# A change to a kernel

A Trainium2 kernel in raw Bass. Each change is traced through the code before it is run; then its result is given, and at the end why.

## The inputs

From the reference program:

~~~python
kernel_name = 'mk_flamingo_gated_d2_seqx_r8_72f58e'
~~~

The reference program's inputs, by name, type and shape:

~~~text
x: float32 [8, 128, 512]
ctx_4096: float32 [8, 128, 512]
mask_SxS2_bk0: bool [128, 128]
g_xattn: float32 [2]
g_ffn: float32 [2]
L0_ffn_lora_A: float32 [8, 16, 512]
L0_ffn_lora_B: float32 [8, 512, 16]
L0_ffn_W: float32 [512, 512]
L0_ffn_bias: float32 [512]
L0_ffn_lora_weights: float32 [8]
L1_xattn_w_q: float32 [512, 512]
L1_xattn_w_k: float32 [128, 512]
L1_xattn_w_v: float32 [128, 512]
L1_xattn_w_out: float32 [512, 512]
L1_ffn_A: float32 [64, 16, 512]
L1_ffn_B: float32 [64, 512, 16]
L1_ffn_Wr: float32 [64, 512]
~~~

## The kernel

This version passes the check below. Parts that the changes do not touch are left out, as marked.

~~~python
from contextlib import ExitStack
import numpy as np
import concourse.bass as bass
from concourse import mybir
F32 = mybir.dt.float32
BF16 = mybir.dt.bfloat16
F32R = mybir.dt.float32r
ALU = mybir.AluOpType
ACT = mybir.ActivationFunctionType
AX = mybir.AxisListType.X
B, S, D = 8, 128, 512
P = 128
C = D // P
PAIRS = B // 2
EPS = 1e-5
DELAYS = 9
TAKEN = -2.0 ** 127
STAND_IN = -1.5 * 2.0 ** 127
FILL = 7
HEADS, GROUPS, DH = 32, 8, 16
HPG = HEADS // GROUPS
PAIRS_G = GROUPS // 2
VW = DH + 1
SLOTS = (0, 1, 0), (0, 0, 1)
TOP_ROW = 3 * 32
STACK = TOP_ROW + 4
EXPERTS, TOPK, RANK = 64, 16, 16
KR = EXPERTS * RANK
KC = KR // P
MATS = ["FA", "FB2", "FC1", "FC2", "FO", "G1", "G2", "H1", "H2", "J1", "J2", "ID"]
# ... lines 31 to 33 left out
    re = r <= S // 2
# ... lines 35 to 59 left out
MATS = list(transform_matrices())
def flamingo_kernel(nc, x, ctx_in, mask, mask_t, gates, w_base, lora_a, lora_b, lora_w, bias, wq, wk, wv, wo,
                    moe_a, moe_b, w_router, mats, parity, out):
    with ExitStack() as st:
        def sb(name, shape, dt=F32):
            return st.enter_context(nc.sbuf_tensor(name, shape, dt))
        def sem(name):
            return st.enter_context(nc.semaphore(name))
        def sems(name):
            return [sem(f"{name}{u}") for u in (0, 1)]
        X = sb("X", [P, B, D])
# ... lines 71 to 76 left out
        par = sb("par", [P, 4])
        g_in = sb("g_in", [P, 4])
        tg = sb("tg", [P, 4])
        WQ = sb("WQ", [P, 2, C, D], F32R)
        WK = sb("WK", [P, 2, C, P], F32R)
        WV = sb("WV", [P, 2, C, P], F32R)
        WO = sb("WO", [P, 2, C, D], F32R)
# ... lines 84 to 86 left out
        ctx_s = sb("ctx_s", [P, 2, D])
        xn = sb("xn", [P, 2, D])
# ... lines 89 to 91 left out
        xT = sb("xT", [P, 2, 2, C, P], F32R)
        early = ExitStack()
        def sb1(name, shape, dt=F32):
            return early.enter_context(nc.sbuf_tensor(name, shape, dt))
        M = sb1("M", [P, len(MATS), S])
# ... lines 97 to 99 left out
        LA = sb1("LA", [P, D])
        LB = sb1("LB", [P, D])
        lw = sb1("lw", [P, 2])
        BI = sb1("BI", [P, D])
# ... lines 104 to 120 left out
        MA = sb("MA", [P, 2, C, KR], F32R)
        MB = sb("MB", [P, 2, KC, D], F32R)
        WR = sb("WR", [P, 2, C, EXPERTS], F32R)
        cT = sb("cT", [P, 2, 2, C, P], F32R)
        qp = sb("qp", [P, 2, 2, D], F32R)
        kp = sb("kp", [P, 2, 2, 2, S], F32R)
        kf = xn[:, :, 0:2 * S].rearrange("p u (e s) -> p u e s", e=2)
        qst = sb("qst", [P, 2, PAIRS_G, D], F32R)
        kst = sb("kst", [P, 2, PAIRS_G, 2, S], F32R)
        vx = sb("vx", [P, 2, GROUPS, VW])
        att, aT = xn, xT
        ET = sb("ET", [P, 4, HPG, S])
        mx = sb("mx", [P, 2, 2, PAIRS_G, HPG])
        mT = sb("mT", [HEADS, 2, 2, S], F32R)
# ... lines 135 to 137 left out
        rl = sb("rl", [P, 2, 2, EXPERTS])
        rt = sb("rt", [P, 2, 2, 8])
        re = sb("re", [P, 2, EXPERTS])
        rk = sb("rk", [P, 2, EXPERTS])
        G = sb("G", [P, 2, EXPERTS])
        rs = sb("rs", [P, 2, 4])
        bank = st.enter_context(nc.psum_tensor("bank", [P, 8, D], F32))
        x_in, ctx_ld = [sem(f"x_in{b}") for b in range(B)], sems("ctx_ld")
# ... lines 146 to 154 left out
        normed = [sem(f"normed{p}") for p in range(4)]
        x_new = [sems(f"x_new{p}_") for p in range(4)]
        b1_mm, b2_mm, a_mm, c1_mm = (sem(n) for n in ("b1_mm", "b2_mm", "a_mm", "c1_mm"))
        c2_mm, cT_mm = sems("c2_mm"), sems("cT_mm")
# ... lines 159 to 166 left out
        xT_mm = [sem(f"xT_mm{p}") for p in range(4)]
        xT_high = [sem(f"xT_high{p}") for p in range(4)]
        xT_low = [sem(f"xT_low{p}") for p in range(4)]
        y_mm = sem("y_mm")
        cT_high, cT_low, q_mm, q_high, q_low, kv_mm, k_set, k_high, k_low, v_set = (
            sem(n) for n in ("cT_high", "cT_low", "q_mm", "q_high", "q_low", "kv_mm", "k_set", "k_high", "k_low", "v_set"))
        ones_set = sem("ones_set")
        stacked, maxima_in = sems("stacked"), sems("maxima_in")
        score_mm, row_max, mT_mm, mT_high, mT_low = (sem(n) for n in ("score_mm", "row_max", "mT_mm", "mT_high", "mT_low"))
        less_mm, probs, av_mm = (sem(n) for n in ("less_mm", "probs", "av_mm"))
        inv_den, att_set, aT_mm, aT_high, aT_low, o_mm = (
            sem(n) for n in ("inv_den", "att_set", "aT_mm", "aT_high", "aT_low", "o_mm"))
# ... lines 179 to 185 left out
        N_ATTN = len(staged)
# ... lines 187 to 189 left out
        def raw_view(like):
            return raw[:, 0:like.shape[1] * like.shape[2]].rearrange("p (c n) -> p c n", c=like.shape[1])
        X_BANK, C_BANK, Q_BANK, K_BANK = (0, 4), (1, 7), (2, 0), (3, 1)
        SCORE_RING, LESS_RING, AV_BANK, SPARE = (4, 7, 2), (3, 0), (5, 6), 1
        block = st.enter_context(nc.Block())
        @block.sync
        def _(sp):
            for u in (0, 1):
                sp.sem_inc(cT_mm[u], 1)
                for p in range(4):
                    sp.sem_inc(x_new[p][u], 1)
            sp.dma_start(M[:], mats).then_inc(mats_in, 16)
            for u in (0, 1):
                sp.dma_start(ctx_s[:, u, :], ctx_in[u]).then_inc(ctx_ld[u], 16)
            for b in range(B):
                sp.dma_start(X[:, b, :], x[b]).then_inc(x_in[b], 16)
            sp.dma_start(raw_view(staged[0][0]), staged[0][0]).then_inc(raw_in, 16)
            with sp.Fori(0, PAIRS - 1) as i:
                for u in (0, 1):
                    sp.wait_ge(c2_mm[u], i + 1)
                    sp.dma_start(ctx_s[:, u, :], ctx_in[2 * i + u + 2]).then_inc(ctx_ld[u], 16)
            for n in range(1, N_ATTN):
                sp.wait_ge(raw_split, n)
                sp.dma_start(raw_view(staged[n][0]), staged[n][0]).then_inc(raw_in, 16)
            for n in range(N_ATTN, len(staged)):
                sp.wait_ge(raw_split, n)
                sp.dma_start(raw_view(staged[n][0]), staged[n][0]).then_inc(raw_in, 16)
            for u in (0, 1):
                sp.wait_ge(c2_mm[u], PAIRS)
            with sp.Fori(0, PAIRS) as i:
                for u in (0, 1):
                    sp.wait_ge(cT_mm[u], i + 1)
                    sp.dma_start(ctx_s[:, u, :], ctx_in[2 * i + u]).then_inc(ctx_ld[u], 16)
                for u in (0, 1):
                    b = 2 * i + u
                    sp.wait_ge(q_low, b + 1)
                    for slot, part in enumerate(SLOTS[0]):
                        for r in range(PAIRS_G):
                            sp.dma_start(qst[32 * slot:32 * slot + 32, u, r, :].bitcast(F32),
                                         qp[32 * r:32 * r + 32, u, part, :].bitcast(F32)).then_inc(stacked[u], 16)
                    sp.wait_ge(k_low, b + 1)
                    for slot, part in enumerate(SLOTS[1]):
                        for r in range(PAIRS_G):
                            sp.dma_start(kst[32 * slot:32 * slot + 32, u, r, :, :].bitcast(F32),
                                         kp[32 * r:32 * r + 32, u, part, :, :].bitcast(F32)).then_inc(stacked[u], 16)
                for u in (0, 1):
                    sp.wait_ge(mT_low, 2 * i + u + 1)
                    for e in (0, 1):
                        for part in (0, 1):
                            row = TOP_ROW + 2 * e + part
                            sp.dma_start(qst[row:row + 1, u, :, :].rearrange("p r (j n) -> p (r j) n", j=HPG).bitcast(F32),
                                         mT[16 * e:16 * e + 16, u, part, :].bitcast(F32)).then_inc(maxima_in[u], 16)
            with sp.Fori(0, PAIRS) as i:
                for u in (0, 1):
                    sp.wait_ge(x_new[3][u], i + 2)
                    sp.dma_start(out[2 * i + u], X[:, 2 * i + u, :]).then_inc(stored, 16)
            sp.wait_ge(stored, 16 * B)
# ... lines 247 to 255 left out
            def inverse_std(p, b, u):
                pool.wait_ge(stats_done[p], b + 1)
                pool.wait_ge(consts_set, 5)
                g.tensor_tensor(rstd[:, bass.ds(b, 1)], stats[:, b, 1:2], neg_half[:], ALU.pow).then_inc(rstd_done[p], 1)
# ... lines 260 to 303 left out
        def _(act):
# ... lines 305 to 317 left out
            def copy(dst, src):
                return a.activation(dst, src, ACT.Copy)
# ... lines 320 to 346 left out
            with act.Fori(0, PAIRS) as i:
                for u in (0, 1):
                    act.wait_ge(xT_mm[1], 2 * i + u + 1)
                    copy(xT[:, u, 0, :, :], bank[:, 4 * u, :]).then_inc(xT_high[1], 1)
            with act.Fori(0, PAIRS) as i:
                for u in (0, 1):
                    b = 2 * i + u
                    act.wait_ge(xT_mm[2], b + 1)
                    copy(xT[:, u, 0, :, :], bank[:, X_BANK[u], :]).then_inc(xT_high[2], 1)
                    act.wait_ge(cT_mm[u], i + 2)
                    copy(cT[:, u, 0, :, :], bank[:, C_BANK[u], :]).then_inc(cT_high, 1)
                for u in (0, 1):
                    b = 2 * i + u
                    act.wait_ge(q_mm, b + 1)
                    copy(qp[:, u, 0, :], bank[:, Q_BANK[u], :]).then_inc(q_high, 1)
                    act.wait_ge(k_set, 2 * b + 2)
                    copy(kp[:, u, 0, :, :], kf[:, u, :, :]).then_inc(k_high, 1)
                for u in (0, 1):
                    act.wait_ge(mT_mm, 2 * i + u + 1)
                    a.activation(mT[:, u, 0, :], bank[0:HEADS, SPARE, 0:S], ACT.Copy, scale=-1.0).then_inc(mT_high, 1)
                for u in (0, 1):
                    b = 2 * i + u
                    for n in range(GROUPS):
                        if n >= 4:
                            act.wait_ge(av_mm, GROUPS * b + n - 3)
                        act.wait_ge(less_mm, GROUPS * b + n + 1)
                        a.activation(ET[:, n % 4, :, :], bank[:, LESS_RING[n % 2], :], ACT.Exp,
                                     scale=DH ** -0.5).then_inc(probs, 1)
                        if u == 1 and n == 3:
                            act.wait_ge(aT_mm, b)
                            copy(aT[:, 0, 0, :, :], bank[:, SPARE, :]).then_inc(aT_high, 1)
                act.wait_ge(aT_mm, 2 * i + 2)
                copy(aT[:, 1, 0, :, :], bank[:, SPARE, :]).then_inc(aT_high, 1)
            with act.Fori(0, PAIRS) as i:
                for u in (0, 1):
# ... lines 382 to 394 left out
        def _(dve):
            v = nc.vector
            def settle():
                v.memset(tick[:], 0.0)
            def token_stats(p, b, u):
                settle()
                v.bn_stats(bn[:, u, :], X[:, b, :]).then_inc(bn_done[p], 1)
                dve.wait_ge(bn_done[p], b + 1)
                settle()
                v.bn_aggr(mv[:, u, :], bn[:, u, :]).then_inc(mv_done[p], 1)
                dve.wait_ge(mv_done[p], b + 1)
                v.tensor_tensor(stats[:, b, :], mv[:, u, :], zero_eps[:], ALU.add).then_inc(stats_done[p], 1)
            def low(dst, whole, high):
                return v.tensor_tensor(dst, whole, high.bitcast(F32), ALU.subtract)
            def normalise(p, b, u):
                dve.wait_ge(rstd_done[p], b + 1)
                v.tensor_scalar(xn[:, u, :], X[:, b, :], stats[:, b, 0:1], rstd[:, bass.ds(b, 1)],
                                ALU.subtract, ALU.mult).then_inc(normed[p], 1)
# ... lines 413 to 424 left out
            def correlation_products(b, u):
                k = 4 * u
                dve.wait_ge(a_mm, b + 1)
                dve.wait_ge(b1_out, b + 1)
                v.tensor_tensor(spec[u][0], bank[:, k + 2, :], B1s[u], ALU.mult).then_inc(corr_prod, 1)
                dve.wait_ge(b2_out, b + 1)
                v.tensor_tensor(spec[u][1], bank[:, k + 2, :], B2s[u], ALU.mult).then_inc(corr_prod, 1)
# ... lines 432 to 515 left out
            def attended(b, u, half):
                m = bank[:, AV_BANK[half], 0:4 * HPG * VW].rearrange("p (h w) -> p h w", w=VW)
                dve.wait_ge(av_mm, GROUPS * b + 4 * half + 4)
                v.reciprocal(iden[:, half, :], m[:, :, DH]).then_inc(inv_den, 1)
                dve.wait_ge(inv_den, 2 * b + half + 1)
                o = att[:, u, half * 256:(half + 1) * 256].rearrange("p (h w) -> p h w", w=DH)
                v.tensor_tensor(o, m[:, :, 0:DH], iden[:, half, :].unsqueeze(2).broadcast_to([P, 4 * HPG, DH]),
                                ALU.mult).then_inc(att_set, 1)
            def add_attention(i, u):
                b = 2 * i + u
                dve.wait_ge(aT_high, b + 1)
                low(aT[:, u, 1, :, :], bank[:, SPARE, :], aT[:, u, 0, :, :]).then_inc(aT_low, 1)
                dve.wait_ge(o_mm, b + 1)
                v.tensor_tensor(X[:, b, :], bank[:, SPARE, :], X[:, b, :], ALU.add).then_inc(x_new[2][u], 1)
                dve.wait_ge(x_new[2][u], i + 2)
                token_stats(3, b, u)
            with dve.Fori(0, PAIRS) as i:
                for u in (0, 1):
                    normalise(2, 2 * i + u, u)
                for u in (0, 1):
                    b = 2 * i + u
                    dve.wait_ge(xT_high[2], b + 1)
                    low(xT[:, u, 1, :, :], bank[:, X_BANK[u], :], xT[:, u, 0, :, :]).then_inc(xT_low[2], 1)
                    dve.wait_ge(cT_high, b + 1)
                    low(cT[:, u, 1, :, :], bank[:, C_BANK[u], :], cT[:, u, 0, :, :]).then_inc(cT_low, 1)
                for u in (0, 1):
                    b = 2 * i + u
                    dve.wait_ge(q_high, b + 1)
                    low(qp[:, u, 1, :], bank[:, Q_BANK[u], :], qp[:, u, 0, :]).then_inc(q_low, 1)
                    dve.wait_ge(kv_mm, b + 1)
                    for e in (0, 1):
                        v.tensor_scalar(kf[:, u, e, :], bank[:, K_BANK[u], 0:S], par[:, e:e + 1], None, ALU.mult).then_inc(k_set, 1)
                    v.tensor_copy(vx[:, u, :, 0:DH], bank[:, K_BANK[u], S:2 * S].rearrange("p (g w) -> p g w", w=DH)).then_inc(v_set, 1)
                    dve.wait_ge(k_high, b + 1)
                    low(kp[:, u, 1, :, :], kf[:, u, :, :], kp[:, u, 0, :, :]).then_inc(k_low, 1)
                for u in (0, 1):
                    b = 2 * i + u
                    for n in range(8):
                        half, r = n // 4, n % 4
                        dve.wait_ge(score_mm, 8 * b + n + 1)
                        v.reduce_max(mx[:, u, :, r, 2 * half:2 * half + 2].rearrange("p e j -> p j e"),
                                     bank[:, SCORE_RING[n % 3], :].rearrange("p (j e s) -> p j e s", j=2, e=2), AX).then_inc(row_max, 1)
                    dve.wait_ge(mT_high, b + 1)
                    v.scalar_tensor_tensor(mT[:, u, 1, :], bank[0:HEADS, SPARE, 0:S], -1.0, mT[:, u, 0, :].bitcast(F32),
                                           ALU.mult, ALU.subtract).then_inc(mT_low, 1)
                attended(2 * i, 0, 0)
                attended(2 * i, 0, 1)
                add_attention(i, 0)
                attended(2 * i + 1, 1, 0)
                attended(2 * i + 1, 1, 1)
                add_attention(i, 1)
            def choose_experts(b, u):
                s = bank[:, 4 * u + 1, 0:EXPERTS]
                dve.wait_ge(r_mm, b + 1)
                settle()
                v.max(rt[:, u, 0, :], s).then_inc(r_top, 1)
                dve.wait_ge(r_top, b + 1)
                v.tensor_scalar(rs[:, u, 0:1], rt[:, u, 0, 0:1], -1.0, None, ALU.mult).then_inc(r_neg, 1)
                v.match_replace(rl[:, u, 0, :], rt[:, u, 0, :], s, TAKEN).then_inc(r_less, 1)
                dve.wait_ge(r_less, b + 1)
                settle()
                v.max(rt[:, u, 1, :], rl[:, u, 0, :]).then_inc(r_top2, 1)
                dve.wait_ge(r_top2, b + 1)
                settle()
                v.match_replace(rl[:, u, 1, :], rt[:, u, 1, :], rl[:, u, 0, :], TAKEN).then_inc(r_less2, 1)
                dve.wait_ge(r_less2, b + 1)
                dve.wait_ge(r_exp, b + 1)
                v.scalar_tensor_tensor(rk[:, u, :], rl[:, u, 1, :], TAKEN, re[:, u, :],
                                       ALU.is_equal, ALU.mult).then_inc(r_kept, 1)
                dve.wait_ge(r_kept, b + 1)
                v.reduce_sum(rs[:, u, 1:2], rk[:, u, :], AX).then_inc(r_sum, 1)
                dve.wait_ge(r_sum, b + 1)
                v.reciprocal(rs[:, u, 2:3], rs[:, u, 1:2]).then_inc(r_inv, 1)
                dve.wait_ge(r_inv, b + 1)
                v.tensor_scalar(G[:, u, :], rk[:, u, :], rs[:, u, 2:3], None, ALU.mult).then_inc(gate_set, 1)
                dve.wait_ge(gate_set, b + 1)
                for q in (0, 1):
                    dve.wait_ge(h_mm, 2 * b + q + 1)
                    v.tensor_tensor(hg[u][:, 32 * q:32 * q + 32, :],
                                    bank[:, 4 * u + 2 + q, :].rearrange("p (k r) -> p k r", r=RANK),
                                    G[:, u, 32 * q:32 * q + 32].unsqueeze(2).broadcast_to([P, 32, RANK]),
                                    ALU.mult).then_inc(hg_set, 1)
# ... lines 598 to 614 left out
        def _(pe):
            t = nc.tensor
            def mm(o, l, r, start=True, stop=True):
                return t.matmul(o, l, r, start=start, stop=stop)
            def mm3(o, l, r, start=True, stop=True):
                mm(o, l[0], r[0], start, False)
                mm(o, l[0], r[1], False, False)
                return mm(o, l[1], r[0], False, stop)
            def transposes(o, src):
                for c in range(C):
                    last = t.transpose(o[:, c * P:(c + 1) * P], src[:, c * P:(c + 1) * P], ident)
                return last
# ... lines 627 to 689 left out
            def transposed_inputs(i, u):
                b = 2 * i + u
                pe.wait_ge(normed[2], b + 1)
                transposes(bank[:, X_BANK[u], :], xn[:, u, :]).then_inc(xT_mm[2], 1)
                pe.wait_ge(ctx_ld[u], 16 * i + 16 * PAIRS + 16)
                transposes(bank[:, C_BANK[u], :], ctx_s[:, u, :]).then_inc(cT_mm[u], 1)
            def projections(i, u):
                b = 2 * i + u
                x_parts = [[xT[:, u, w, c, :] for w in (0, 1)] for c in range(C)]
                c_parts = [[cT[:, u, w, c, :] for w in (0, 1)] for c in range(C)]
                pe.wait_ge(xT_low[2], b + 1)
                for j in range(HPG):
                    js = slice(j * P, (j + 1) * P)
                    for c in range(C):
                        last = mm3(bank[:, Q_BANK[u], js], [WQ[:, w, c, js] for w in (0, 1)], x_parts[c], c == 0, c == C - 1)
                last.then_inc(q_mm, 1)
                pe.wait_ge(cT_low, b + 1)
                for c in range(C):
                    mm3(bank[:, K_BANK[u], 0:P], [WK[:, w, c, :] for w in (0, 1)], c_parts[c], c == 0, c == C - 1)
                for c in range(C):
                    last = mm3(bank[:, K_BANK[u], P:2 * P], c_parts[c], [WV[:, w, c, :] for w in (0, 1)], c == 0, c == C - 1)
                last.then_inc(kv_mm, 1)
            def scores_for_max(i, u):
                b = 2 * i + u
                pe.wait_ge(stacked[u], 16 * 24 * i + 16 * 24)
                for n in range(8):
                    half, r = n // 4, n % 4
                    o = bank[:, SCORE_RING[n % 3], :]
                    if n >= 3:
                        pe.wait_ge(row_max, 8 * b + n - 2)
                    elif u == 1:
                        pe.wait_ge(row_max, 8 * b)
                    elif n == 0:
                        pe.wait_ge(xT_low[2], b + 2)
                    elif n == 1:
                        pe.wait_ge(cT_low, b + 2)
                    else:
                        pe.wait_ge(q_low, b + 1)
                    mm(o, ident_bf[:], never[:, 0, :].unsqueeze(1).broadcast_to([P, 4, S]), stop=False)
                    for jl in (0, 1):
                        j = 2 * half + jl
                        last = mm(o[:, jl * 256:(jl + 1) * 256], qst[0:TOP_ROW, u, r, j * P:(j + 1) * P],
                                  kst[0:TOP_ROW, u, r, :, :], False, jl == 1)
                    last.then_inc(score_mm, 1)
            def turned_maxima(i, u):
                b = 2 * i + u
                if u == 0:
                    pe.wait_ge(k_low, b + 2)
                    pe.wait_ge(v_set, b + 2)
                else:
                    pe.wait_ge(mT_low, b)
                pe.wait_ge(row_max, 8 * b + 8)
                t.transpose(bank[0:HEADS, SPARE, 0:S], mx[:, u, :, :, :].rearrange("p e r j -> p (e r j)"), ident).then_inc(mT_mm, 1)
            def scores_less_max(i, u, g):
                b = 2 * i + u
                o = bank[:, LESS_RING[g % 2], :]
                if g == 0:
                    pe.wait_ge(maxima_in[u], 64 * i + 64)
                if g >= 2:
                    pe.wait_ge(probs, GROUPS * b + g - 1)
                elif u == 1:
                    pe.wait_ge(probs, GROUPS * b)
                elif g == 0:
                    pe.wait_ge(v_set, b + 1)
                    pe.wait_ge(k_low, b + 1)
                else:
                    pe.wait_ge(q_low, b + 2)
                mm(o, ident_bf[:], never[:, 1, :].unsqueeze(1).broadcast_to([P, HPG, S]), stop=False)
                mm(o, kst[attn_rows, u, g // 2, g % 2, :], qst[attn_rows, u, g // 2, :], False, True).then_inc(less_mm, 1)
            def attend(i, u, g):
                b = 2 * i + u
                if g % 4 == 0:
                    if u == 1:
                        pe.wait_ge(att_set, 2 * b - 1 + g // 4)
                pe.wait_ge(probs, GROUPS * b + g + 1)
                for j in range(HPG):
                    at = (g % 4 * HPG + j) * VW
                    last = mm(bank[:, AV_BANK[g // 4], at:at + VW], ET[:, g % 4, j, :], vx[:, u, g, :])
                last.then_inc(av_mm, 1)
            def turned_attention(i, u):
                b = 2 * i + u
                pe.wait_ge(att_set, 2 * b + 2)
                if u == 0:
                    pe.wait_ge(mT_low, b + 2)
                else:
                    pe.wait_ge(x_new[2][0], i + 2)
                transposes(bank[:, SPARE, :], att[:, u, :]).then_inc(aT_mm, 1)
            def output_projection(i, u):
                b = 2 * i + u
                pe.wait_ge(aT_low, b + 1)
                for c in range(C):
                    last = mm3(bank[:, SPARE, :], [aT[:, u, w, c, :] for w in (0, 1)], [WO[:, w, c, :] for w in (0, 1)],
                               c == 0, c == C - 1)
                last.then_inc(o_mm, 1)
            with pe.Fori(0, PAIRS) as i:
                pe.wait_ge(x_new[2][1], i + 1)
                for u in (0, 1):
                    transposed_inputs(i, u)
                for u in (0, 1):
                    projections(i, u)
# ... lines 790 to 792 left out
                for u in (0, 1):
                    for g in range(GROUPS + 1):
                        if g < GROUPS:
                            scores_less_max(i, u, g)
                        if g > 0:
                            attend(i, u, g - 1)
                        if u == 1 and g == 2:
                            turned_attention(i, 0)
                        if u == 1 and g == 5:
                            output_projection(i, 0)
                turned_attention(i, 1)
                output_projection(i, 1)
            pe.wait_ge(raw_split, len(staged))
# ... lines 806 to 837 left out
def kernel(x, ctx_4096, mask_SxS2_bk0, g_xattn, g_ffn, L0_ffn_lora_A, L0_ffn_lora_B, L0_ffn_W, L0_ffn_bias,
# ... lines 839 to 842 left out
    def rows_by_chunk(w):
        return w.reshape(-1, P, w.shape[-1]).transpose(1, 0, 2)
# ... lines 845 to 867 left out
    for name, a in arrays.items():
        a = np.ascontiguousarray(a)
        ins[f"in_{name}"] = a
        args.append(nc.dram_tensor(f"in_{name}", a.shape, mybir.dt.from_np(a.dtype), kind="ExternalInput").ap())
    out = nc.dram_tensor("out", (B, S, D), F32, kind="ExternalOutput").ap()
# ... lines 873 to 876 left out
~~~

## The check

Each version is built for the chip and then run in the instruction-level simulator with its race detector on. The run must end, and the outputs must be finite and agree with the reference within bounds. A version can fail by a data race, a semaphore race, a deadlock, NaN or inf, wrong values, a read of memory that it has not written, or a refusal by the build. The simulator fills memory that was never written with NaN and refuses most reads of bytes that still belong to an earlier tile.

## Change 1, to the kernel above

~~~diff
--- before.py
+++ after.py
@@ -121,13 +121,14 @@
         MA = sb("MA", [P, 2, C, KR], F32R)
         MB = sb("MB", [P, 2, KC, D], F32R)
         WR = sb("WR", [P, 2, C, EXPERTS], F32R)
-        cT = sb("cT", [P, 2, 2, C, P], F32R)
-        qp = sb("qp", [P, 2, 2, D], F32R)
+        cT = sb("cT", [P, C, 2, 2, P], F32R)
+        qp = sb("qp", [P, 2, 2, HPG, S], F32R)
         kp = sb("kp", [P, 2, 2, 2, S], F32R)
-        kf = xn[:, :, 0:2 * S].rearrange("p u (e s) -> p u e s", e=2)
+        kf = sb("kf", [P, 2, 2, S])
         qst = sb("qst", [P, 2, PAIRS_G, D], F32R)
         kst = sb("kst", [P, 2, PAIRS_G, 2, S], F32R)
         vx = sb("vx", [P, 2, GROUPS, VW])
+        xT3 = xT.rearrange("p u w c n -> p (u w c n)").rearrange("p (c w u n) -> p c w u n", c=C, w=2, u=2)
         att, aT = xn, xT
         ET = sb("ET", [P, 4, HPG, S])
         mx = sb("mx", [P, 2, 2, PAIRS_G, HPG])
@@ -135,12 +136,12 @@
         iden = sb("iden", [P, 2, 4 * HPG])
         hg = [ET[:, 2 * u:2 * u + 2, :, :].rearrange("p a h (k r) -> p (a h k) r", r=RANK) for u in (0, 1)]
         hT = [qst[:, u, :, :].rearrange("p a (c n) -> p a c n", n=P).rearrange("p (w a) c n -> p w (a c) n", w=2) for u in (0, 1)]
-        rl = sb("rl", [P, 2, 2, EXPERTS])
-        rt = sb("rt", [P, 2, 2, 8])
-        re = sb("re", [P, 2, EXPERTS])
-        rk = sb("rk", [P, 2, EXPERTS])
-        G = sb("G", [P, 2, EXPERTS])
-        rs = sb("rs", [P, 2, 4])
+        rl = ctx_s[:, :, 0:2 * EXPERTS].rearrange("p u (k e) -> p u k e", k=2)
+        re, rk, G = (ctx_s[:, :, k * EXPERTS:(k + 1) * EXPERTS] for k in (2, 3, 4))
+        rt = ctx_s[:, :, 5 * EXPERTS:5 * EXPERTS + 16].rearrange("p u (k e) -> p u k e", k=2)
+        rs = ctx_s[:, :, 5 * EXPERTS + 16:5 * EXPERTS + 20]
+        q_turn = nc.dram_tensor("q_turn", (P, 2, 2, HPG * S), F32, kind="Internal").ap()
+        k_turn = nc.dram_tensor("k_turn", (P, 2, 2, 2 * S), F32, kind="Internal").ap()
         bank = st.enter_context(nc.psum_tensor("bank", [P, 8, D], F32))
         x_in, ctx_ld = [sem(f"x_in{b}") for b in range(B)], sems("ctx_ld")
         mats_in, gate_in, mask_in = sem("mats_in"), sem("gate_in"), sem("mask_in")
@@ -168,10 +169,11 @@
         xT_high = [sem(f"xT_high{p}") for p in range(4)]
         xT_low = [sem(f"xT_low{p}") for p in range(4)]
         y_mm = sem("y_mm")
-        cT_high, cT_low, q_mm, q_high, q_low, kv_mm, k_set, k_high, k_low, v_set = (
-            sem(n) for n in ("cT_high", "cT_low", "q_mm", "q_high", "q_low", "kv_mm", "k_set", "k_high", "k_low", "v_set"))
+        cT_high, cT_low, q_mm, q_high, q_low, k_mm, v_mm, k_set, k_high, k_low, v_set = (
+            sem(n) for n in ("cT_high", "cT_low", "q_mm", "q_high", "q_low", "k_mm", "v_mm", "k_set", "k_high", "k_low", "v_set"))
         ones_set = sem("ones_set")
         stacked, maxima_in = sems("stacked"), sems("maxima_in")
+        q_away, k_away = sem("q_away"), sem("k_away")
         score_mm, row_max, mT_mm, mT_high, mT_low = (sem(n) for n in ("score_mm", "row_max", "mT_mm", "mT_high", "mT_low"))
         less_mm, probs, av_mm = (sem(n) for n in ("less_mm", "probs", "av_mm"))
         inv_den, att_set, aT_mm, aT_high, aT_low, o_mm = (
@@ -189,13 +191,14 @@
         staged += [(moe_b[:, c0:c0 + 4, :], MB[:, :, c0:c0 + 4, :], 3, 2.0) for c0 in (0, 4)]
         def raw_view(like):
             return raw[:, 0:like.shape[1] * like.shape[2]].rearrange("p (c n) -> p c n", c=like.shape[1])
-        X_BANK, C_BANK, Q_BANK, K_BANK = (0, 4), (1, 7), (2, 0), (3, 1)
-        SCORE_RING, LESS_RING, AV_BANK, SPARE = (4, 7, 2), (3, 0), (5, 6), 1
+        RING, LESS_RING, AV_BANK, SPARE = (0, 1, 2), (3, 4), (5, 6), 7
+        STEPS = 2 * GROUPS
+        AHEAD = {0: ("x", 0), 1: ("x", 1), 2: ("c", 0), 4: ("c", 1), 6: ("q", 0), 9: ("q", 1), 11: ("k", 0), 13: ("v", 1)}
+        AHEAD_BANK = {("x", 0): 0, ("x", 1): 1, ("c", 0): 2, ("c", 1): 0, ("q", 0): 1, ("q", 1): 2, ("k", 0): 0, ("v", 1): 2}
         block = st.enter_context(nc.Block())
         @block.sync
         def _(sp):
             for u in (0, 1):
-                sp.sem_inc(cT_mm[u], 1)
                 for p in range(4):
                     sp.sem_inc(x_new[p][u], 1)
             sp.dma_start(M[:], mats).then_inc(mats_in, 16)
@@ -216,22 +219,25 @@
                 sp.dma_start(raw_view(staged[n][0]), staged[n][0]).then_inc(raw_in, 16)
             for u in (0, 1):
                 sp.wait_ge(c2_mm[u], PAIRS)
-            with sp.Fori(0, PAIRS) as i:
-                for u in (0, 1):
-                    sp.wait_ge(cT_mm[u], i + 1)
-                    sp.dma_start(ctx_s[:, u, :], ctx_in[2 * i + u]).then_inc(ctx_ld[u], 16)
-                for u in (0, 1):
-                    b = 2 * i + u
-                    sp.wait_ge(q_low, b + 1)
+                sp.dma_start(ctx_s[:, u, :], ctx_in[u]).then_inc(ctx_ld[u], 16)
+            def stack(pair, after_group):
+                sp.wait_ge(q_low, 2 * pair + 2)
+                sp.dma_start(q_turn, qp[:].rearrange("p w u j n -> p w u (j n)").bitcast(F32)).then_inc(q_away, 16)
+                sp.wait_ge(k_low, pair + 1)
+                sp.dma_start(k_turn, kp[:].rearrange("p w u e n -> p w u (e n)").bitcast(F32)).then_inc(k_away, 16)
+                sp.wait_ge(q_away, 16 * pair + 16)
+                for u in (0, 1):
+                    if after_group:
+                        after_group(u)
                     for slot, part in enumerate(SLOTS[0]):
-                        for r in range(PAIRS_G):
-                            sp.dma_start(qst[32 * slot:32 * slot + 32, u, r, :].bitcast(F32),
-                                         qp[32 * r:32 * r + 32, u, part, :].bitcast(F32)).then_inc(stacked[u], 16)
-                    sp.wait_ge(k_low, b + 1)
+                        sp.dma_start(qst[32 * slot:32 * slot + 32, u, :, :].bitcast(F32),
+                                     q_turn.rearrange("(r p) w u n -> w u p r n", p=32)[part, u]).then_inc(stacked[u], 16)
+                    if u == 0:
+                        sp.wait_ge(k_away, 16 * pair + 16)
                     for slot, part in enumerate(SLOTS[1]):
-                        for r in range(PAIRS_G):
-                            sp.dma_start(kst[32 * slot:32 * slot + 32, u, r, :, :].bitcast(F32),
-                                         kp[32 * r:32 * r + 32, u, part, :, :].bitcast(F32)).then_inc(stacked[u], 16)
+                        sp.dma_start(kst[32 * slot:32 * slot + 32, u, :, :, :].rearrange("p r e n -> p r (e n)").bitcast(F32),
+                                     k_turn.rearrange("(r p) w u n -> w u p r n", p=32)[part, u]).then_inc(stacked[u], 16)
+            def maxima(i):
                 for u in (0, 1):
                     sp.wait_ge(mT_low, 2 * i + u + 1)
                     for e in (0, 1):
@@ -239,6 +245,14 @@
                             row = TOP_ROW + 2 * e + part
                             sp.dma_start(qst[row:row + 1, u, :, :].rearrange("p r (j n) -> p (r j) n", j=HPG).bitcast(F32),
                                          mT[16 * e:16 * e + 16, u, part, :].bitcast(F32)).then_inc(maxima_in[u], 16)
+            stack(0, None)
+            with sp.Fori(0, PAIRS - 1) as i:
+                for u in (0, 1):
+                    sp.wait_ge(cT_mm[u], i + 1)
+                    sp.dma_start(ctx_s[:, u, :], ctx_in[2 * i + u + 2]).then_inc(ctx_ld[u], 16)
+                maxima(i)
+                stack(i + 1, lambda u: sp.wait_ge(less_mm, STEPS * i + GROUPS * (u + 1)))
+            maxima(PAIRS - 1)
             with sp.Fori(0, PAIRS) as i:
                 for u in (0, 1):
                     sp.wait_ge(x_new[3][u], i + 2)
@@ -348,35 +362,46 @@
                 for u in (0, 1):
                     act.wait_ge(xT_mm[1], 2 * i + u + 1)
                     copy(xT[:, u, 0, :, :], bank[:, 4 * u, :]).then_inc(xT_high[1], 1)
-            with act.Fori(0, PAIRS) as i:
-                for u in (0, 1):
-                    b = 2 * i + u
-                    act.wait_ge(xT_mm[2], b + 1)
-                    copy(xT[:, u, 0, :, :], bank[:, X_BANK[u], :]).then_inc(xT_high[2], 1)
-                    act.wait_ge(cT_mm[u], i + 2)
-                    copy(cT[:, u, 0, :, :], bank[:, C_BANK[u], :]).then_inc(cT_high, 1)
-                for u in (0, 1):
-                    b = 2 * i + u
-                    act.wait_ge(q_mm, b + 1)
-                    copy(qp[:, u, 0, :], bank[:, Q_BANK[u], :]).then_inc(q_high, 1)
-                    act.wait_ge(k_set, 2 * b + 2)
-                    copy(kp[:, u, 0, :, :], kf[:, u, :, :]).then_inc(k_high, 1)
+            def ahead_high(pair, item, n):
+                o = bank[:, AHEAD_BANK[item, n], :]
+                if item == "x":
+                    act.wait_ge(xT_mm[2], 2 * pair + n + 1)
+                    copy(xT3[:, :, 0, n, :], o.rearrange("p (c n) -> p c n", c=C)).then_inc(xT_high[2], 1)
+                elif item == "c":
+                    act.wait_ge(cT_mm[n], pair + 1)
+                    copy(cT[:, :, 0, n, :], o.rearrange("p (c n) -> p c n", c=C)).then_inc(cT_high, 1)
+                elif item == "q":
+                    act.wait_ge(q_mm, 2 * pair + n + 1)
+                    for u in (0, 1):
+                        copy(qp[:, 0, u, 2 * n:2 * n + 2, :],
+                             o.rearrange("p (j u n) -> p j u n", j=2, u=2)[:, :, u, :]).then_inc(q_high, 1)
+                elif item == "k":
+                    act.wait_ge(k_set, 2 * pair + 2)
+                    copy(kp[:, 0, :, :, :], kf[:]).then_inc(k_high, 1)
+            def minus_maxima(i):
                 for u in (0, 1):
                     act.wait_ge(mT_mm, 2 * i + u + 1)
                     a.activation(mT[:, u, 0, :], bank[0:HEADS, SPARE, 0:S], ACT.Copy, scale=-1.0).then_inc(mT_high, 1)
-                for u in (0, 1):
-                    b = 2 * i + u
-                    for n in range(GROUPS):
-                        if n >= 4:
-                            act.wait_ge(av_mm, GROUPS * b + n - 3)
-                        act.wait_ge(less_mm, GROUPS * b + n + 1)
-                        a.activation(ET[:, n % 4, :, :], bank[:, LESS_RING[n % 2], :], ACT.Exp,
-                                     scale=DH ** -0.5).then_inc(probs, 1)
-                        if u == 1 and n == 3:
-                            act.wait_ge(aT_mm, b)
-                            copy(aT[:, 0, 0, :, :], bank[:, SPARE, :]).then_inc(aT_high, 1)
+            def attention(i, ahead):
+                minus_maxima(i)
+                for s in range(STEPS):
+                    if s >= 4:
+                        act.wait_ge(av_mm, STEPS * i + s - 3)
+                    act.wait_ge(less_mm, STEPS * i + s + 1)
+                    a.activation(ET[:, s % 4, :, :], bank[:, LESS_RING[s % 2], :], ACT.Exp,
+                                 scale=DH ** -0.5).then_inc(probs, 1)
+                    if ahead and s in AHEAD:
+                        ahead_high(i + 1, *AHEAD[s])
+                    if s == 12:
+                        act.wait_ge(aT_mm, 2 * i + 1)
+                        copy(aT[:, 0, 0, :, :], bank[:, SPARE, :]).then_inc(aT_high, 1)
                 act.wait_ge(aT_mm, 2 * i + 2)
                 copy(aT[:, 1, 0, :, :], bank[:, SPARE, :]).then_inc(aT_high, 1)
+            for item in AHEAD.values():
+                ahead_high(0, *item)
+            with act.Fori(0, PAIRS - 1) as i:
+                attention(i, True)
+            attention(PAIRS - 1, False)
             with act.Fori(0, PAIRS) as i:
                 for u in (0, 1):
                     b = 2 * i + u
@@ -521,49 +546,82 @@
                 o = att[:, u, half * 256:(half + 1) * 256].rearrange("p (h w) -> p h w", w=DH)
                 v.tensor_tensor(o, m[:, :, 0:DH], iden[:, half, :].unsqueeze(2).broadcast_to([P, 4 * HPG, DH]),
                                 ALU.mult).then_inc(att_set, 1)
+            def attention_low(i, u):
+                dve.wait_ge(aT_high, 2 * i + u + 1)
+                low(aT[:, u, 1, :, :], bank[:, SPARE, :], aT[:, u, 0, :, :]).then_inc(aT_low, 1)
             def add_attention(i, u):
                 b = 2 * i + u
-                dve.wait_ge(aT_high, b + 1)
-                low(aT[:, u, 1, :, :], bank[:, SPARE, :], aT[:, u, 0, :, :]).then_inc(aT_low, 1)
                 dve.wait_ge(o_mm, b + 1)
                 v.tensor_tensor(X[:, b, :], bank[:, SPARE, :], X[:, b, :], ALU.add).then_inc(x_new[2][u], 1)
                 dve.wait_ge(x_new[2][u], i + 2)
                 token_stats(3, b, u)
-            with dve.Fori(0, PAIRS) as i:
-                for u in (0, 1):
-                    normalise(2, 2 * i + u, u)
-                for u in (0, 1):
-                    b = 2 * i + u
-                    dve.wait_ge(xT_high[2], b + 1)
-                    low(xT[:, u, 1, :, :], bank[:, X_BANK[u], :], xT[:, u, 0, :, :]).then_inc(xT_low[2], 1)
-                    dve.wait_ge(cT_high, b + 1)
-                    low(cT[:, u, 1, :, :], bank[:, C_BANK[u], :], cT[:, u, 0, :, :]).then_inc(cT_low, 1)
-                for u in (0, 1):
-                    b = 2 * i + u
-                    dve.wait_ge(q_high, b + 1)
-                    low(qp[:, u, 1, :], bank[:, Q_BANK[u], :], qp[:, u, 0, :]).then_inc(q_low, 1)
-                    dve.wait_ge(kv_mm, b + 1)
+            def ahead_low(pair, item, n):
+                o = bank[:, AHEAD_BANK[item, n], :]
+                if item == "x":
+                    dve.wait_ge(xT_high[2], 2 * pair + n + 1)
+                    low(xT3[:, :, 1, n, :], o.rearrange("p (c n) -> p c n", c=C), xT3[:, :, 0, n, :]).then_inc(xT_low[2], 1)
+                elif item == "c":
+                    dve.wait_ge(cT_high, 2 * pair + n + 1)
+                    low(cT[:, :, 1, n, :], o.rearrange("p (c n) -> p c n", c=C), cT[:, :, 0, n, :]).then_inc(cT_low, 1)
+                elif item == "q":
+                    dve.wait_ge(q_high, 4 * pair + 2 * n + 2)
+                    js = slice(2 * n, 2 * n + 2)
+                    for u in (0, 1):
+                        last = low(qp[:, 1, u, js, :], o.rearrange("p (j u n) -> p j u n", j=2, u=2)[:, :, u, :],
+                                   qp[:, 0, u, js, :])
+                    last.then_inc(q_low, 1)
+                elif item == "k":
+                    dve.wait_ge(k_mm, pair + 1)
                     for e in (0, 1):
-                        v.tensor_scalar(kf[:, u, e, :], bank[:, K_BANK[u], 0:S], par[:, e:e + 1], None, ALU.mult).then_inc(k_set, 1)
-                    v.tensor_copy(vx[:, u, :, 0:DH], bank[:, K_BANK[u], S:2 * S].rearrange("p (g w) -> p g w", w=DH)).then_inc(v_set, 1)
-                    dve.wait_ge(k_high, b + 1)
-                    low(kp[:, u, 1, :, :], kf[:, u, :, :], kp[:, u, 0, :, :]).then_inc(k_low, 1)
-                for u in (0, 1):
-                    b = 2 * i + u
-                    for n in range(8):
-                        half, r = n // 4, n % 4
-                        dve.wait_ge(score_mm, 8 * b + n + 1)
-                        v.reduce_max(mx[:, u, :, r, 2 * half:2 * half + 2].rearrange("p e j -> p j e"),
-                                     bank[:, SCORE_RING[n % 3], :].rearrange("p (j e s) -> p j e s", j=2, e=2), AX).then_inc(row_max, 1)
-                    dve.wait_ge(mT_high, b + 1)
-                    v.scalar_tensor_tensor(mT[:, u, 1, :], bank[0:HEADS, SPARE, 0:S], -1.0, mT[:, u, 0, :].bitcast(F32),
-                                           ALU.mult, ALU.subtract).then_inc(mT_low, 1)
-                attended(2 * i, 0, 0)
-                attended(2 * i, 0, 1)
-                add_attention(i, 0)
-                attended(2 * i + 1, 1, 0)
+                        v.tensor_scalar(kf[:, :, e, :], o[:, 0:2 * S].rearrange("p (u n) -> p u n", u=2), par[:, e:e + 1], None,
+                                        ALU.mult).then_inc(k_set, 1)
+                    values(pair, 0)
+                    dve.wait_ge(k_high, pair + 1)
+                    low(kp[:, 1, :, :, :], kf[:], kp[:, 0, :, :, :]).then_inc(k_low, 1)
+            def values(pair, u):
+                dve.wait_ge(v_mm, 2 * pair + u + 1)
+                v.tensor_copy(vx[:, u, :, 0:DH], bank[:, AHEAD_BANK["kv"[u], u], (2 + u) * S:(3 + u) * S]
+                              .rearrange("p (g w) -> p g w", w=DH)).then_inc(v_set, 1)
+            def row_maxima(b, u):
+                for n in range(8):
+                    half, r = n // 4, n % 4
+                    dve.wait_ge(score_mm, 8 * b + n + 1)
+                    v.reduce_max(mx[:, u, :, r, 2 * half:2 * half + 2].rearrange("p e j -> p j e"),
+                                 bank[:, RING[n % 3], :].rearrange("p (j e s) -> p j e s", j=2, e=2), AX).then_inc(row_max, 1)
+            def maxima_low(b, u):
+                dve.wait_ge(mT_high, b + 1)
+                v.scalar_tensor_tensor(mT[:, u, 1, :], bank[0:HEADS, SPARE, 0:S], -1.0, mT[:, u, 0, :].bitcast(F32),
+                                       ALU.mult, ALU.subtract).then_inc(mT_low, 1)
+            def attention(i, ahead):
+                row_maxima(2 * i, 0)
+                maxima_low(2 * i, 0)
+                if ahead:
+                    for u in (0, 1):
+                        normalise(2, 2 * i + 2 + u, u)
+                row_maxima(2 * i + 1, 1)
+                maxima_low(2 * i + 1, 1)
+                for s in range(STEPS):
+                    if ahead and s in AHEAD:
+                        ahead_low(i + 1, *AHEAD[s])
+                    if s in (5, 9, 13):
+                        attended(2 * i + s // 13, s // 13, (s - 5) // 4 % 2)
+                    if s == 12:
+                        attention_low(i, 0)
+                    if s == 15:
+                        add_attention(i, 0)
                 attended(2 * i + 1, 1, 1)
+                if ahead:
+                    values(i + 1, 1)
+                attention_low(i, 1)
                 add_attention(i, 1)
+            for u in (0, 1):
+                normalise(2, u, u)
+            for item in AHEAD.values():
+                ahead_low(0, *item)
+            values(0, 1)
+            with dve.Fori(0, PAIRS - 1) as i:
+                attention(i, True)
+            attention(PAIRS - 1, False)
             def choose_experts(b, u):
                 s = bank[:, 4 * u + 1, 0:EXPERTS]
                 dve.wait_ge(r_mm, b + 1)
@@ -687,44 +745,53 @@
             pe.wait_ge(ready_bf, 2)
             pe.wait_ge(ones_set, 6)
             attn_rows = slice(0, STACK)
-            def transposed_inputs(i, u):
-                b = 2 * i + u
-                pe.wait_ge(normed[2], b + 1)
-                transposes(bank[:, X_BANK[u], :], xn[:, u, :]).then_inc(xT_mm[2], 1)
-                pe.wait_ge(ctx_ld[u], 16 * i + 16 * PAIRS + 16)
-                transposes(bank[:, C_BANK[u], :], ctx_s[:, u, :]).then_inc(cT_mm[u], 1)
-            def projections(i, u):
-                b = 2 * i + u
-                x_parts = [[xT[:, u, w, c, :] for w in (0, 1)] for c in range(C)]
-                c_parts = [[cT[:, u, w, c, :] for w in (0, 1)] for c in range(C)]
-                pe.wait_ge(xT_low[2], b + 1)
-                for j in range(HPG):
-                    js = slice(j * P, (j + 1) * P)
+            def ahead_mm(pair, item, n):
+                o = bank[:, AHEAD_BANK[item, n], :]
+                if item == "x":
+                    pe.wait_ge(normed[2], 2 * pair + n + 1)
+                    transposes(o, xn[:, n, :]).then_inc(xT_mm[2], 1)
+                elif item == "c":
+                    pe.wait_ge(ctx_ld[n], 16 * pair + 16 * PAIRS + 16)
+                    if n == 1:
+                        pe.wait_ge(xT_low[2], 2 * pair + 1)
+                    transposes(o, ctx_s[:, n, :]).then_inc(cT_mm[n], 1)
+                elif item == "q":
+                    pe.wait_ge(xT_low[2], 2 * pair + 2)
+                    if n == 1:
+                        pe.wait_ge(cT_low, 2 * pair + 1)
+                    for j in (0, 1):
+                        js = slice((2 * n + j) * P, (2 * n + j + 1) * P)
+                        for c in range(C):
+                            last = mm3(o[:, j * 2 * S:(j + 1) * 2 * S], [WQ[:, w, c, js] for w in (0, 1)],
+                                       [xT3[:, c, w, :, :] for w in (0, 1)], c == 0, c == C - 1)
+                    last.then_inc(q_mm, 1)
+                elif item == "k":
+                    pe.wait_ge(cT_low, 2 * pair + 2)
                     for c in range(C):
-                        last = mm3(bank[:, Q_BANK[u], js], [WQ[:, w, c, js] for w in (0, 1)], x_parts[c], c == 0, c == C - 1)
-                last.then_inc(q_mm, 1)
-                pe.wait_ge(cT_low, b + 1)
+                        last = mm3(o[:, 0:2 * S], [WK[:, w, c, :] for w in (0, 1)], [cT[:, c, w, :, :] for w in (0, 1)],
+                                   c == 0, c == C - 1)
+                    last.then_inc(k_mm, 1)
+                    values_mm(o, 0)
+                elif item == "v":
+                    pe.wait_ge(q_low, 2 * pair + 2)
+                    values_mm(o, 1)
+            def values_mm(o, u):
                 for c in range(C):
-                    mm3(bank[:, K_BANK[u], 0:P], [WK[:, w, c, :] for w in (0, 1)], c_parts[c], c == 0, c == C - 1)
-                for c in range(C):
-                    last = mm3(bank[:, K_BANK[u], P:2 * P], c_parts[c], [WV[:, w, c, :] for w in (0, 1)], c == 0, c == C - 1)
-                last.then_inc(kv_mm, 1)
+                    last = mm3(o[:, (2 + u) * S:(3 + u) * S], [cT[:, c, w, u, :] for w in (0, 1)],
+                               [WV[:, w, c, :] for w in (0, 1)], c == 0, c == C - 1)
+                last.then_inc(v_mm, 1)
             def scores_for_max(i, u):
                 b = 2 * i + u
-                pe.wait_ge(stacked[u], 16 * 24 * i + 16 * 24)
+                pe.wait_ge(stacked[u], 16 * 6 * i + 16 * 6)
+                if u == 0:
+                    pe.wait_ge(v_set, b + 2)
                 for n in range(8):
                     half, r = n // 4, n % 4
-                    o = bank[:, SCORE_RING[n % 3], :]
+                    o = bank[:, RING[n % 3], :]
                     if n >= 3:
                         pe.wait_ge(row_max, 8 * b + n - 2)
                     elif u == 1:
                         pe.wait_ge(row_max, 8 * b)
-                    elif n == 0:
-                        pe.wait_ge(xT_low[2], b + 2)
-                    elif n == 1:
-                        pe.wait_ge(cT_low, b + 2)
-                    else:
-                        pe.wait_ge(q_low, b + 1)
                     mm(o, ident_bf[:], never[:, 0, :].unsqueeze(1).broadcast_to([P, 4, S]), stop=False)
                     for jl in (0, 1):
                         j = 2 * half + jl
@@ -734,74 +801,65 @@
             def turned_maxima(i, u):
                 b = 2 * i + u
                 if u == 0:
-                    pe.wait_ge(k_low, b + 2)
-                    pe.wait_ge(v_set, b + 2)
+                    pe.wait_ge(x_new[2][1], i + 1)
                 else:
                     pe.wait_ge(mT_low, b)
                 pe.wait_ge(row_max, 8 * b + 8)
                 t.transpose(bank[0:HEADS, SPARE, 0:S], mx[:, u, :, :, :].rearrange("p e r j -> p (e r j)"), ident).then_inc(mT_mm, 1)
-            def scores_less_max(i, u, g):
-                b = 2 * i + u
-                o = bank[:, LESS_RING[g % 2], :]
+            def scores_less_max(i, s):
+                u, g = s // GROUPS, s % GROUPS
+                o = bank[:, LESS_RING[s % 2], :]
                 if g == 0:
                     pe.wait_ge(maxima_in[u], 64 * i + 64)
-                if g >= 2:
-                    pe.wait_ge(probs, GROUPS * b + g - 1)
-                elif u == 1:
-                    pe.wait_ge(probs, GROUPS * b)
-                elif g == 0:
-                    pe.wait_ge(v_set, b + 1)
-                    pe.wait_ge(k_low, b + 1)
-                else:
-                    pe.wait_ge(q_low, b + 2)
+                if s >= 2:
+                    pe.wait_ge(probs, STEPS * i + s - 1)
                 mm(o, ident_bf[:], never[:, 1, :].unsqueeze(1).broadcast_to([P, HPG, S]), stop=False)
                 mm(o, kst[attn_rows, u, g // 2, g % 2, :], qst[attn_rows, u, g // 2, :], False, True).then_inc(less_mm, 1)
-            def attend(i, u, g):
-                b = 2 * i + u
-                if g % 4 == 0:
-                    if u == 1:
-                        pe.wait_ge(att_set, 2 * b - 1 + g // 4)
-                pe.wait_ge(probs, GROUPS * b + g + 1)
+            def attend(i, s):
+                u, g = s // GROUPS, s % GROUPS
+                if u == 1 and g % 4 == 0:
+                    pe.wait_ge(att_set, 4 * i + 1 + g // 4)
+                pe.wait_ge(probs, STEPS * i + s + 1)
                 for j in range(HPG):
                     at = (g % 4 * HPG + j) * VW
-                    last = mm(bank[:, AV_BANK[g // 4], at:at + VW], ET[:, g % 4, j, :], vx[:, u, g, :])
+                    last = mm(bank[:, AV_BANK[g // 4], at:at + VW], ET[:, s % 4, j, :], vx[:, u, g, :])
                 last.then_inc(av_mm, 1)
             def turned_attention(i, u):
-                b = 2 * i + u
-                pe.wait_ge(att_set, 2 * b + 2)
+                pe.wait_ge(att_set, 4 * i + 2 * u + 2)
                 if u == 0:
-                    pe.wait_ge(mT_low, b + 2)
+                    pe.wait_ge(mT_low, 2 * i + 2)
                 else:
                     pe.wait_ge(x_new[2][0], i + 2)
                 transposes(bank[:, SPARE, :], att[:, u, :]).then_inc(aT_mm, 1)
             def output_projection(i, u):
-                b = 2 * i + u
-                pe.wait_ge(aT_low, b + 1)
+                pe.wait_ge(aT_low, 2 * i + u + 1)
                 for c in range(C):
                     last = mm3(bank[:, SPARE, :], [aT[:, u, w, c, :] for w in (0, 1)], [WO[:, w, c, :] for w in (0, 1)],
                                c == 0, c == C - 1)
                 last.then_inc(o_mm, 1)
-            with pe.Fori(0, PAIRS) as i:
-                pe.wait_ge(x_new[2][1], i + 1)
-                for u in (0, 1):
-                    transposed_inputs(i, u)
-                for u in (0, 1):
-                    projections(i, u)
+            def attention(i, ahead):
                 for u in (0, 1):
                     scores_for_max(i, u)
                     turned_maxima(i, u)
-                for u in (0, 1):
-                    for g in range(GROUPS + 1):
-                        if g < GROUPS:
-                            scores_less_max(i, u, g)
-                        if g > 0:
-                            attend(i, u, g - 1)
-                        if u == 1 and g == 2:
-                            turned_attention(i, 0)
-                        if u == 1 and g == 5:
-                            output_projection(i, 0)
+                for s in range(STEPS):
+                    scores_less_max(i, s)
+                    if s >= 2:
+                        attend(i, s - 2)
+                    if ahead and s in AHEAD:
+                        ahead_mm(i + 1, *AHEAD[s])
+                    if s == 11:
+                        turned_attention(i, 0)
+                    if s == 14:
+                        output_projection(i, 0)
+                attend(i, STEPS - 2)
+                attend(i, STEPS - 1)
                 turned_attention(i, 1)
                 output_projection(i, 1)
+            for item in AHEAD.values():
+                ahead_mm(0, *item)
+            with pe.Fori(0, PAIRS - 1) as i:
+                attention(i, True)
+            attention(PAIRS - 1, False)
             pe.wait_ge(raw_split, len(staged))
             with pe.Fori(0, PAIRS) as i:
                 for u in (0, 1):
~~~

### Trace

1. Hunks in order.
- Buffers: `cT` becomes [P, C, 2, 2, P] (c, w, u), `qp` and `kp` are indexed (w, u), `kf` gets its own 2 KiB per partition, and `xT3` is a second view of `xT`.
- Scratch: `rl`, `rt`, `re`, `rk`, `G`, `rs` move into `ctx_s`; `q_turn` and `k_turn` are new DRAM tensors.
- Semaphores: `kv_mm` splits into `k_mm` and `v_mm`; `q_away` and `k_away` are new.
- Banks: `RING` 0–2, `LESS_RING` 3–4, `AV_BANK` 5–6, `SPARE` 7; `AHEAD` puts the next pair's projections into banks 0–2.
- SP: bounce through DRAM, `stack`, `maxima`; the extra `cT_mm` increment goes.
- ACT, DVE, PE: prologue for pair 0, `attention(i, True)` three times, `attention(3, False)` once.

2. Space. Added: `kf` 2·2·128·4 = 2048 bytes. Removed: 1024 + 128 + 3·512 + 32 = 2720. The total shrinks by 672. In `ctx_s` the scratch ends at column 320 + 20 = 340, below 512.

3. Is `ctx_s` still in use when the expert scratch is written? The last load is pair 3's, read by `transposes(o, ctx_s[:, n, :])` under `ctx_ld[n]` 16·3 + 64 + 16 = 128. Loads: 64 before, 16 for pair 0, 48 in the loop, so 128. DVE waits `cT_high`, which follows `cT_mm`, long before `choose_experts`. The printed users are ordered; the ACT writer of `re` is in omitted lines.

4. DRAM bounce. `q_turn` read view [part, u] is [32, 4, 512], equal to `qst[32*slot:..., u, :, :]`; `k_turn` gives [32, 4, 256]. Partition blocking sits on the DRAM side, as the Trainium skill's DMA page wants. The read waits `q_away` 16·pair + 16, or `k_away` for keys. Per u, `stacked` gets 3 + 3 DMAs = 96, the new constant 16·6. Can pair 1 overwrite `q_turn` while pair 0's stacks read it? The write needs `q_low` 4, from PE's q1 at s = 9, after PE waited `stacked[0]` and `stacked[1]` at 96. Ordered. ACT's overwrite of `qp` descends from the same PE waits, which follow SP's `q_away` wait; `kp` follows `k_away` likewise.

5. `qst` and `kst` reuse: `sp.wait_ge(less_mm, STEPS * i + GROUPS * (u + 1))` asks 8 for u = 0 and 16 for u = 1 at i = 0, so every read of that half is finished. `maxima(i+1)` follows `mT_low`, which follows PE's later transposes.

6. Aliases `att = xn` and `aT = xT`. Trip i = 1: `normalise(2, 4, 0)` follows DVE's `o_mm` wait for pair 0's last projection, which follows the transposes of `att`. `attended(2, 0, 0)` at s = 5 writes `xn[0]` after DVE waited `xT_high` at s = 0, so x0's transpose has read it. `aT[:, 0, 0]` overlaps xT3's c = 0; ACT writes it at s = 12 after `aT_mm`, posted by PE at s = 11 behind q1 at s = 9. Matmuls complete in program order, so the reads of `xT3` are over. The next x0 copy follows `xT_mm[2]`, issued after `output_projection(i, 1)`.

7. `vx` and `ET`. `values(i+1, 0)` at s = 11 follows DVE's wait for `av_mm` 16i + 8 at s = 9; `values(i+1, 1)` follows 16i + 16. ACT waits `av_mm` 16i + s − 3 from s = 4; for s < 4 its `less_mm` wait is behind the preceding pair's `attend` on PE.

8. Deadlock walk, i = 0. PE s = 4 needs `probs` 3, from ACT s = 2. PE s = 10 runs attend(8), needing `att_set` 1 from DVE s = 5, which needs `av_mm` 4 from PE s = 5. DVE s = 9 needs `av_mm` 8 from PE s = 9. PE s = 11 turns attention after `att_set` 2. PE s = 14 projects after `aT_low` 1, which needs ACT s = 12 and so `less_mm` 13, from PE s = 12. The last attend(15) needs `probs` 16. No cycle. SP only follows; PE's next scores need `stacked` 192, which needs `less_mm` 16, already posted.

9. Banks 3–7. `attend` at s = 10 returns to bank 5 after `att_set` 4i + 1, and at s = 14 to bank 6 after 4i + 2. SPARE is handed over by `x_new[2][1]`, `mT_low`, `x_new[2][0]`. LESS_RING waits `probs` two back.

10. Ahead banks, pair 0. x0 is bank 0, x1 bank 1, c0 bank 2. c1 in bank 0 waits `xT_low` 1. q0 in bank 1 waits `xT_low` 2. q1 in bank 2 waits `cT_low` 1. k in bank 0 waits `cT_low` 2. v in bank 2 waits `q_low` 2. Before each hand-over ACT's read precedes DVE's read. Scores of pair 0 wait `v_set` 2, the last DVE reading of these banks.

11. What does `k_mm` cover inside bank 0? PE issues four `mm3` into `o[:, 0:2 * S]`, then `last.then_inc(k_mm, 1)`, then immediately `values_mm(o, 0)` with the same `o`: twelve matmuls into `o[:, 2S:3S]`, columns 256–383 of bank 0, and only their last posts `v_mm`. DVE at "k" does `dve.wait_ge(k_mm, pair + 1)` and then two `v.tensor_scalar(kf[:, :, e, :], o[:, 0:2 * S]...` reads of bank 0. Its wait on `v_mm` stands later, in `values(pair, 0)`. Does anything hold PE between? `values_mm` contains no wait. Does anything hold DVE? In the prologue its preceding op is q1's low part, which can finish before K's matmuls end, so the reads may start while PE writes values.

12. Do disjoint columns excuse it? A bank is 512 fp32, all 2 KiB; columns 0–255 and 256–383 lie in one bank over all 128 partitions, hence every quadrant. The Trainium skill's PSUM page says a TensorE write and a VectorE read in one bank and quadrant at once raise `PSUM_COLLISION`, disjoint columns included, and that the hardware does not arbitrate. The old code read bank K only after `kv_mm`, posted after both K and V; the split removed that cover. The values for u = 1 escape: bank 2, read only under `v_mm` 2·pair + 2.

13. Would the data be wrong otherwise? V's `start` clears flags over bank 0 but not data, and K's accumulation has ended. Shapes agree: K's output is 256 columns from `cT[:, c, w, :, :]`. No value error shows.

14. Weighing. The first fault met is the prologue's k item: PE writes bank 0 in `values_mm(o, 0)` while DVE, released by `k_mm`, reads bank 0, with no semaphore between them; it repeats for every later pair at s = 11. The remaining reuses close by counted waits. The forecast is a PSUM bank conflict; the doubt is whether the detector counts disjoint columns of one bank.

Verdict before the run: it fails with a data race (chance of passing: 24 in 100).

### Result

The version failed with a data race.

~~~text
PsumBankConflict: PSUM bank conflict (core 0): DVE READ(bank) and the earlier PE WRITE(bank) both use PSUM bank 0, partitions 0-31, and nothing orders them: the earlier instruction is PE instruction #404 and engine DVE is only synchronized with PE instructions through #392.
Prior Instruction I-1913 :  PE Matmult out=[dt.float32@bank_set+256:[[4096, 128], [1, 128]]] in=[dt.float32r@WV_set+384:[[1024, 128], [1, 128]], dt.float32r@cT_set+1792:[[2048, 128], [1, 128]]] start_tensor_calc=False stop_tensor_calc=True tile_size=(128, 128) tile_position=(0, 0)  update:S[v_mm]++1
Current Instruction I-1174 : DVE TensorScalarPtr wait:S[k_mm]>=1 out=[dt.float32@kf_set:[[512, 128], [256, 2], [1, 128]]] in=[dt.float32@bank_set:[[4096, 128], [1, 256]], dt.float32@par_set:[[4, 128], [1, 1]]] op0=AluOpType.mult reverse0=False op1=AluOpType.bypass reverse1=False apply_transpose=False is_tensor_scalar_addr=False is_scalar_tensor_tensor=False is_tensor_tensor_scan=False negate_second_output=False  update:S[k_set]++1
~~~

## Trying a fix

Steps 11 and 12 already found this fault. PE #404, `I-1913`, is the closing matmul of `values_mm(o, 0)` at bank column 256 and posts `v_mm`; DVE `I-1174` reads bank 0 after only `k_mm` 1, synchronized through #392. The key reads need `v_mm` `2 * pair + 1`.

~~~diff
--- before.py
+++ after.py
@@ -573,4 +573,5 @@
                 elif item == "k":
                     dve.wait_ge(k_mm, pair + 1)
+                    dve.wait_ge(v_mm, 2 * pair + 1)
                     for e in (0, 1):
                         v.tensor_scalar(kf[:, :, e, :], o[:, 0:2 * S].rearrange("p (u n) -> p u n", u=2), par[:, e:e + 1], None,
~~~

The added wait places both `kf` reads after PE's last write to bank 0 for this item. PE posts `v_mm` without waiting between `k_mm` and it, so no cycle arises. The count is `2 * pair + 1`, since each pair posts twice in PE order, and the later post is ordered after the counted one. Bank 2 already has its own wait. The remaining doubt is a fault in later trips or in left-out lines that this first stop hid. Chance of passing: 85 in 100.

The patched version passed the check.

The run confirms that the added `v_mm` wait clears the conflict and that the check meets no second fault behind it; the patched version was not run on a chip. It cures the fault. Given up is the overlap of DVE's key reads with the values matmuls of u = 0, and the `k_mm` wait beside it is now redundant. A PE wait for `k_set` at `2 * pair + 2` before `values_mm(o, 0)` would also separate the two.

## Why change 1 failed

The deciding rule is from the Trainium skill's PSUM page: two engines must not access one bank and quadrant at once, whichever columns each uses. Before the change `kv_mm` was posted after both the K and the V matmuls, so one wait protected the read.

A chip would be exposed too: by that page it does not arbitrate, and colliding reads mostly return wrong data.

The trace in hindsight. Steps 11 and 12 decided it, and both hold: no wait in `values_mm`, and disjoint columns in one bank. The first run settles step 14's doubt: the detector does count disjoint columns of one bank. The repeat at s = 11 in later pairs follows from the same lines; the first run stopped before reaching it, and the patched version passed through those trips with the same wait. Step 3 left the ACT writer of `re` to left-out lines and said so; the patched version's pass shows no fault there. Step 14's statement that the remaining reuses are closed by counted waits agrees with that pass.

To carry over. When one completion semaphore for a PSUM bank is split in two, check that a wait, on the reader or on PE, keeps the read apart from every matmul that writes a bank and quadrant the read touches, not only from those writing the columns it reads.
